# A change to a kernel

A Trainium2 kernel in raw Bass. Each change is traced through the code before it is run; then its result is given, and at the end why.

## The inputs

From the reference program:

~~~python
kernel_name = 'mk_metaformer_d4_conv_nchw512_r4_a529e8'
~~~

The reference program's inputs, by name, type and shape:

~~~text
x: float32 [4, 128, 16, 16]
L0_conv_w_top: float32 [16, 128, 1, 1]
L0_conv_b_top: float32 [16]
L0_conv_w_center: float32 [16, 128, 1, 1]
L0_conv_b_center: float32 [16]
L0_conv_w_bottom: float32 [128, 128, 3, 3]
L0_conv_b_bottom: float32 [128]
L0_conv_w_out: float32 [128, 128, 3, 3]
L0_conv_b_out: float32 [128]
L0_ffn_gate_w: float32 [1, 128, 8]
L0_ffn_experts: float32 [8, 128, 128]
L1_conv_K_w: float32 [49, 128]
L1_conv_K_b: float32 [49]
L1_conv_conv0_w: float32 [128, 128]
L1_conv_conv0_b: float32 [128]
L1_conv_ln_w: float32 [128, 7, 7]
L1_conv_ln_b: float32 [128, 7, 7]
L1_conv_conv1_w: float32 [128, 128]
L1_conv_conv1_b: float32 [128]
L1_ffn_Wg: float32 [128, 8]
L1_ffn_W1: float32 [8, 128, 512]
L1_ffn_W2: float32 [8, 512, 128]
L2_conv_w_offset: float32 [3, 1, 3]
L2_conv_w_deform: float32 [1, 1, 3]
L2_conv_b_deform: float32 [1]
L2_ffn_Wg: float32 [128, 8]
L2_ffn_W1: float32 [8, 128, 512]
L2_ffn_b1: float32 [8, 512]
L2_ffn_W2: float32 [8, 512, 128]
L2_ffn_b2: float32 [8, 128]
L3_conv_conv_w: float32 [128, 1, 1, 1]
L3_conv_scale: float32 [1]
L3_conv_wf: float32 [1]
L3_ffn_w1: float32 [8, 128, 256]
L3_ffn_b1: float32 [8, 256]
L3_ffn_w2: float32 [8, 256, 128]
L3_ffn_b2: float32 [8, 128]
L3_ffn_wg: float32 [128, 8]
L3_ffn_bg: float32 [8]
~~~

## The kernel

This version passes the check below. Parts that the changes do not touch are left out, as marked.

~~~python
from contextlib import ExitStack
import numpy as np
import concourse.bass as bass
from concourse import mybir
F32 = mybir.dt.float32
F32R = mybir.dt.float32r
BF16 = mybir.dt.bfloat16
ALU = mybir.AluOpType
ACT = mybir.ActivationFunctionType
AX = mybir.AxisListType
C = 128
B = 4
SIDE = 16
PIX = SIDE * SIDE
N = B * PIX
HALF = N // 2
TT = N // C
PAD = SIDE + 2
PAB = 16
E = 8
TOPK0 = N // B // E
KW = 7
KK = KW * KW
POOL_T = 5
TH = 0.01
SALIENCY_AREA = 56 * 56
BIG = 3.0e38
GRID = SIDE + KW // 2
FREQ = (GRID * GRID - 1) // 2
QF = -(-(1 + 3 * FREQ) // C)
PARAM = {}
for _name, _cols in [
    ("b_bottom", 1), ("b_out", 1), ("b_top", 1), ("b_center", 1), ("w_top", PAB), ("w_center", PAB),
    ("gate_w", E), ("K_w", KK), ("K_b", 1), ("conv0_w", C), ("conv0_b", 1), ("ln_w", KK), ("ln_b", KK),
    ("conv1_w", C), ("conv1_b", C), ("Wg1", E), ("w_offset", 9), ("w_deform", 3), ("b_deform", 1),
    ("Wg2", E), ("L2_b1", E * 4), ("L2_b2", E), ("conv_w", C), ("scale", 1), ("wf", 1),
    ("wg3", E), ("bg3", E), ("L3_b1", E * 2), ("L3_b2", E),
]:
    PARAM[_name] = (sum(c for _, c in PARAM.values()), _cols)
PARAM_COLS = sum(c for _, c in PARAM.values())
CONST = {}
for _name, _cols in [("center", C), ("mean", C), ("eps6", 1), ("eps5", 1), ("ident", C), ("ones", C),
                     ("minus_i", 1), ("shift", 3 * C), ("base", 3 * C)]:
    CONST[_name] = (sum(c for _, c in CONST.values()), _cols)
NORM_CONSTS = CONST["ident"][0]
CONST_COLS = sum(c for _, c in CONST.values())
UNITS = 2 * E
MOE = [
    dict(layer=1, ln=3, q=4, act="Silu", router="Wg1", b1=None, b2=None),
    dict(layer=2, ln=5, q=4, act="Gelu", router="Wg2", b1="L2_b1", b2="L2_b2"),
    dict(layer=3, ln=7, q=2, act="Relu", router="wg3", b1="L3_b1", b2="L3_b2"),
]
START_CLOCK = 7
STAGGERED = (1, 7)
LN_EPS = ["eps6", "eps5"] * 4
SIGNALS = [
    "x0_loaded", "x1_loaded", "params_loaded", "norm_consts_loaded", "consts_loaded", "wb_loaded", "wo_loaded", "we_loaded", "dft_loaded", "rows_stored", "scores0_in", "scores1_in",
    "moe1_loaded", "moe2_loaded", "moe3_loaded", "stored",
    "borders_zero", "quiet_zero", "wb_split", "wo_split", "we_split", "pool_step",
    "centered", "squared", "variance", "log_var", "rstd", "normed", "norm_hi", "norm_lo",
    "dve_step",
    "proj_done", "top_ready", "center_ready", "scores_done", "score_max", "max_turned", "max_diag", "max_spread",
    "neg_max", "exp_done", "exp_summed", "exp_recip",
    "bottom_done", "bottom_biased", "bottom_turned", "bottom_ready", "mixed", "mix_added", "mix_hi", "mix_lo",
    "out_conv_done", "x1_ready",
    "gates_done", "expert_out", "expert_kept", "sink_in", "sink_sum", "plan_turned", "plan_ready",
    "gate_ready", "gated", "gated_sum", "pool_gated", "pool_sum",
    "picked", "picked_turned", "combined", "combined_turned", "x2_ready",
    "keys_done", "key_max", "key_exp", "key_diag", "key_turned", "key_ready", "img_turned", "img_ready_act", "img_ready_dve",
    "filt_done", "filt_in", "filt0_done", "stat_in", "stat_sum", "filt_rstd_ln", "filt_rstd", "filt_act", "filt1_done", "filt1_ready",
    "img_freq", "img_freq_kept", "filt_freq", "freq_mult", "img_back", "x3_ready",
    "pooled_in", "offset_done", "pos_ready", "dist_done", "hat_ready", "deform_done", "deform_exp", "x5_ready",
    "alpha_in", "one_added", "sal_done", "sal_rectified", "sal_ready", "sal_sig", "x7_ready",
    "logits_done", "exp_in", "exp_out", "routed", "route_turned", "rows_ready",
    "w1_split", "w2_high", "w2_split", "hidden_sums", "bias_kept", "hidden", "hidden_hi_act", "hidden_hi_dve", "hidden_lo", "part_sums", "scaled",
    "state_added",
]
def metaformer(nc, dram, out):
    ctx = ExitStack()
    with ctx:
        def sb(name, shape, dt=F32, scope=ctx):
            return scope.enter_context(nc.sbuf_tensor(name, shape, dt))
        s = {name: ctx.enter_context(nc.semaphore(name)) for name in SIGNALS}
        x = sb("x", [C, N])
        xn = sb("xn", [C, N])
        xh = sb("xh", [C, N], F32R)
        xl = sb("xl", [C, N], F32R)
        sq = sb("sq", [C, N])
        rstd = sb("rstd", [C, N])
        par = sb("par", [C, PARAM_COLS])
        cst = sb("cst", [C, CONST_COLS])
        quiet = sb("quiet", [C, 512], BF16)
        wa = sb("wa", [C, E, 1024])
        wb = sb("wb", [C, E, 1024])
        dft_x = sb("dft_x", [C, 2, QF * C])
        dft_k = sb("dft_k", [KK, QF * C])
        dft_o = sb("dft_o", [C, QF, PIX])
        shiftw = sb("shiftw", [C, 3, C])
        small = sb("small", [C, 1024])
        ps = ctx.enter_context(nc.psum_tensor("ps", [C, 8, 512], F32))
        with ExitStack() as scope:
            xp = sb("xp", [C, B, PAD, PAD], scope=scope)
            xph = sb("xph", [C, B, PAD, PAD], F32R, scope)
            xpl = sb("xpl", [C, B, PAD, PAD], F32R, scope)
            yp = sb("yp", [C, B, PAD, PAD], scope=scope)
            w33 = sb("w33", [C, 2, 9 * C], scope=scope)
            w33h = sb("w33h", [C, 2, 9 * C], F32R, scope)
            w33l = sb("w33l", [C, 2, 9 * C], F32R, scope)
            expo = sb("expo", [C, B, 2, PIX], scope=scope)
# ... lines 110 to 130 left out
        with ExitStack() as scope:
            hid = sb("hid", [C, 2, 4, 512], scope=scope)
            hidh = sb("hidh", [C, 2, 4, 512], F32R, scope)
            hidl = sb("hidl", [C, 2, 4, 512], F32R, scope)
            rows = sb("rows", [E, N], scope=scope)
            scores_all = sb("scores_all", [C, 2, N], scope=scope)
            wst_h = sb("wst_h", [C, 2, 1024], F32R, scope)
            wst_l = sb("wst_l", [C, 2, 1024], F32R, scope)
        parts = rstd
        at = [0]
        def piece(cols, rows=C):
            at[0] += cols
            assert at[0] <= 1024
            return small[0:rows, at[0] - cols:at[0]]
# ... lines 145 to 153 left out
        def p(name, rows=C):
            at0, cols = PARAM[name]
            return par[0:rows, at0:at0 + cols]
        def k(name, rows=C):
            at0, cols = CONST[name]
            return cst[0:rows, at0:at0 + cols]
        ident = k("ident")
        def half(t, h):
            return t[:, h * HALF:(h + 1) * HALF]
        def bank(n, rows=C, cols=512, first=0):
            return ps[0:rows, n, first:first + cols]
        def f32(t):
            return t.bitcast(F32)
        def tiles(t):
            return t.rearrange("p (t e) -> p t e", e=E)
        def over(t, n):
            return t.unsqueeze(2).to_broadcast([t.shape[0], t.shape[1], n])
        def again(t, n):
            return t.unsqueeze(1).to_broadcast([t.shape[0], n, t.shape[1]])
        def inside(t, b):
            return t[:, b, 1:1 + SIDE, 1:1 + SIDE]
        def x_ready(eng, version, h):
            if version == 0:
                eng.wait_ge(s[f"x{h}_loaded"], 16)
            elif version in (4, 6, 8):
                eng.wait_ge(s["state_added"], UNITS * (version // 2 - 1) - 1 + h)
            else:
                eng.wait_ge(s[f"x{version}_ready"], h + 1)
        def wait_count(eng, name, value):
            if not isinstance(value, int) or value > 0:
                eng.wait_ge(s[name], value)
        CHUNKS = [sum(MOE[j]["q"] for j in range(m)) * UNITS for m in range(3)]
        block = ctx.enter_context(nc.Block())
        @block.sync
        def _(sp):
            def load_scores(m, e, q):
                sp.dma_start(scores_all[:, q, :], dram["rows"][m, bass.ds(e, 1), :].to_broadcast([C, N])).then_inc(s[f"scores{q}_in"], 16)
            def spread_scores(m):
                sp.wait_ge(s["rows_ready"], 2 * m + 2)
                sp.dma_start(dram["rows"][m], rows[:]).then_inc(s["rows_stored"], 16)
                sp.wait_ge(s["rows_stored"], 16 * (m + 1))
                for q in range(2):
                    wait_count(sp, "scaled", UNITS * m + 2 * (q - 1))
                    load_scores(m, q, q)
                with sp.Fori(0, E // 2 - 1) as i:
                    for q in range(2):
                        sp.wait_ge(s["scaled"], i * 4 + (UNITS * m + 2 * (q + 1)))
                        load_scores(m, i * 2 + (q + 2), q)
            sp.dma_start(cst[:, 0:NORM_CONSTS], dram["consts"][:, 0:NORM_CONSTS]).then_inc(s["norm_consts_loaded"], 16)
            for h in range(2):
                sp.dma_start(half(x, h).rearrange("p (b n) -> p b n", b=2),
                             dram["x"][2 * h:2 * h + 2].rearrange("b c n -> c b n")).then_inc(s[f"x{h}_loaded"], 16)
            sp.dma_start(par[:], dram["params"]).then_inc(s["params_loaded"], 16)
            sp.dma_start(w33[:, 0], dram["w_bottom"]).then_inc(s["wb_loaded"], 16)
            sp.dma_start(cst[:, NORM_CONSTS:], dram["consts"][:, NORM_CONSTS:]).then_inc(s["consts_loaded"], 16)
            sp.dma_start(w33[:, 1], dram["w_out"]).then_inc(s["wo_loaded"], 16)
            sp.dma_start(we[:], dram["w_experts"]).then_inc(s["we_loaded"], 16)
            sp.dma_start(wa[:], dram["moe1"]).then_inc(s["moe1_loaded"], 16)
            sp.dma_start(dft_x[:], dram["dft_x"]).then_inc(s["dft_loaded"], 16)
            sp.dma_start(dft_k[:], dram["dft_k"]).then_inc(s["dft_loaded"], 16)
            sp.dma_start(dft_o[:], dram["dft_o"]).then_inc(s["dft_loaded"], 16)
            sp.wait_ge(s["x2_ready"], 2)
            sp.dma_start(wb[:], dram["moe2"]).then_inc(s["moe2_loaded"], 16)
            spread_scores(0)
            sp.wait_ge(s["w2_split"], E)
            sp.dma_start(wa[:, :, 0:512], dram["moe3"]).then_inc(s["moe3_loaded"], 16)
            spread_scores(1)
            spread_scores(2)
            for h in range(2):
                x_ready(sp, 8, h)
                sp.dma_start(out[2 * h:2 * h + 2].rearrange("b c n -> c b n"),
                             half(x, h).rearrange("p (b n) -> p b n", b=2)).then_inc(s["stored"], 16)
            sp.wait_ge(s["stored"], 32)
        @block.gpsimd
        def _(pool):
# ... lines 229 to 231 left out
            def split(hi, lo, src, done, n):
                pool.tensor_copy(hi, src).then_inc(s["pool_step"], 1)
                pool.wait_ge(s["pool_step"], n)
                pool.tensor_tensor(lo, src, f32(hi), ALU.subtract).then_inc(done, 1)
# ... lines 236 to 253 left out
            for m, spec in enumerate(MOE):
                src = wb if spec["layer"] == 2 else wa
                unit0 = UNITS * m
                if m == 0:
                    x_ready(pool, 2, 1)
                pool.wait_ge(s[f"moe{spec['layer']}_loaded"], 16)
                def split_half(e, q, first, done):
                    at0, at1 = first * spec["q"] * C, (first + 1) * spec["q"] * C
                    pool.tensor_copy(wst_h[:, q, at0:at1], src[:, e, at0:at1])
                    pool.drain()
                    pool.tensor_tensor(wst_l[:, q, at0:at1], src[:, e, at0:at1], f32(wst_h[:, q, at0:at1]),
                                       ALU.subtract).then_inc(s[done], 1)
                def split_first(e, q):
                    wait_count(pool, "hidden_sums", e * (2 * spec["q"]) + (CHUNKS[m] - 2 * spec["q"]))
                    split_half(e, q, 0, "w1_split")
                def split_second(e, q, high_by_act=False):
                    if high_by_act:
                        at0, at1 = spec["q"] * C, 2 * spec["q"] * C
                        pool.tensor_tensor(wst_l[:, q, at0:at1], src[:, e, at0:at1], f32(wst_h[:, q, at0:at1]),
                                           ALU.subtract).then_inc(s["w2_split"], 1)
                        return
                    wait_count(pool, "part_sums", e * 2 + (unit0 - 2))
                    split_half(e, q, 1, "w2_split")
                def add_parts(e, halves=(0, 1), high_by_act=False):
                    for h in halves:
                        if high_by_act and h == 1:
                            pool.wait_ge(s["w2_high"], e + 1)
                        pool.wait_ge(s["scaled"], e * 2 + (unit0 + h + 1))
                        pool.tensor_tensor(half(x, h), half(x, h), half(parts, h), ALU.add).then_inc(s["state_added"], 1)
                for q in range(2):
                    split_first(q, q)
                    split_second(q, q)
                with pool.Fori(0, E // 2 - 1) as i:
                    for q in range(2):
                        split_first(i * 2 + (q + 2), q)
                        add_parts(i * 2 + q, high_by_act=spec["layer"] == 3)
                        split_second(i * 2 + (q + 2), q, spec["layer"] == 3)
                add_parts(E - 2)
                add_parts(E - 1, halves=(0,))
        @block.tensor
        def _(pe):
            def mm3(o, wh, wl, xhi, xlo, start=True, stop=True):
                pe.matmul(o, wh, xhi, start=start, stop=False)
                pe.matmul(o, wl, xhi, start=False, stop=False)
                return pe.matmul(o, wh, xlo, start=False, stop=stop)
            def center(n, h):
                x_ready(pe, n, h)
                pe.matmul(bank(h), k("center"), half(x, h), start=True, stop=True).then_inc(s["centered"], 1)
            def variance(n, h):
                pe.wait_ge(s["squared"], 2 * n + h + 1)
                pe.matmul(bank(2 + h), k("mean"), half(sq, h), start=True, stop=True).then_inc(s["variance"], 1)
            def norm(n):
                if n in STAGGERED:
                    for h in range(2):
                        if (n, h) != (1, 0):
                            center(n, h)
                            variance(n, h)
                else:
                    for h in range(2):
                        center(n, h)
                    for h in range(2):
                        variance(n, h)
            def keep_clock(n, b):
                for _ in range(n):
                    pe.matmul(bank(b), quiet[:, 0:C], quiet[:], start=True, stop=True)
            pe.wait_ge(s["quiet_zero"], 1)
            keep_clock(START_CLOCK, 7)
            pe.wait_ge(s["norm_consts_loaded"], 16)
            norm(0)
            pe.wait_ge(s["params_loaded"], 16)
            for h in range(2):
                pe.wait_ge(s["normed"], h + 1)
                window = xp[:, 2 * h:2 * h + 2, 1:1 + SIDE, 1:1 + SIDE]
                for w, b0 in (("w_top", 0), ("w_center", 2)):
                    pe.matmul(bank(b0 + h, PAB), p(w), window, start=True, stop=True).then_inc(s["proj_done"], 1)
            def conv33(which, hi, lo, hi_done, lo_done, n0, done, halves=(0, 1), between={}):
                for h in halves:
                    pe.wait_ge(hi_done, n0 + h + 1)
                    pe.wait_ge(lo_done, n0 + h + 1)
                    for t in range(9):
# ... lines 334 to 337 left out
                        wl = w33l[:, which, t * C:(t + 1) * C]
                        win = (slice(None), slice(2 * h, 2 * h + 2), slice(dy, dy + SIDE), slice(dx, dx + SIDE))
                        last = mm3(bank(4 + h), wh, wl, hi[win], lo[win], start=(t == 0), stop=(t == 8))
                    last.then_inc(done, 1)
            def scores(b):
                pe.wait_ge(s["top_ready"], b // 2 + 1)
                pe.wait_ge(s["center_ready"], b // 2 + 1)
                if b == 0:
                    pe.wait_ge(s["top_ready"], 2)
                    pe.wait_ge(s["center_ready"], 2)
                for j in range(2):
                    last = pe.matmul(bank(b, cols=PIX, first=j * PIX), top[:, b * PIX + j * C:b * PIX + (j + 1) * C],
                                     cen[:, b * PIX:(b + 1) * PIX], start=True, stop=True)
                last.then_inc(s["scores_done"], 1)
            def turn_max():
                pe.wait_ge(s["consts_loaded"], 16)
                pe.wait_ge(s["score_max"], B)
                pe.transpose(bank(6, B, C), mx, ident).then_inc(s["max_turned"], 1)
            def spread_max():
                pe.wait_ge(s["max_diag"], 1)
                pe.matmul(bank(6, cols=B, first=256), k("ones", B), mxd, start=True, stop=True).then_inc(s["max_spread"], 1)
            pe.wait_ge(s["wb_split"], 1)
            conv33(0, xph, xpl, s["norm_hi"], s["norm_lo"], 0, s["bottom_done"],
                   between={**{(0, 3 + b): lambda b=b: scores(b) for b in range(B)}, (1, 0): turn_max, (1, 1): spread_max})
            pe.wait_ge(s["neg_max"], 1)
            for t in range(TT):
                if t % 4 == 0:
                    pe.wait_ge(s["bottom_biased"], t // 4 + 1)
                last = pe.transpose(bank(6 + t // 4, cols=C, first=t % 4 * C), bot[:, t * C:(t + 1) * C], ident)
                if t % 4 == 3:
                    last.then_inc(s["bottom_turned"], 1)
# ... lines 369 to 371 left out
            for b in range(B):
                for par_ in range(2):
                    for j in range(2):
                        last = pe.matmul(bank(6 + b // 2, cols=C, first=(b % 2) * PIX + par_ * C),
                                         expo[:, b, j, par_::2], bot_t[:, 2 * b + j, :], start=(j == 0), stop=(j == 1))
                last.then_inc(s["mixed"], 1)
            def gates(h):
                pe.wait_ge(s["normed"], 3 + h)
                if h == 0:
                    pe.wait_ge(s["x1_ready"], 1)
                for t in range(4 * h, 4 * h + 4):
                    last = pe.matmul(bank(4, cols=E, first=t * E), xn[:, t * C:(t + 1) * C], p("gate_w"), start=True, stop=True)
                return last
            pe.wait_ge(s["wo_split"], 1)
# ... lines 386 to 395 left out
            def expert_rows(n):
                t, g = divmod(n, 2)
                if n >= 4:
                    pe.wait_ge(s["expert_kept"], n - 3)
                o = bank(ring[n % 4])
                cols, ecols = slice(t * C, (t + 1) * C), slice(g * 512, (g + 1) * 512)
                pe.matmul(o, xh[:, cols], weh[:, ecols], start=True, stop=False)
                pe.matmul(o, xh[:, cols], wel[:, ecols], start=False, stop=False)
                pe.matmul(o, xl[:, cols], weh[:, ecols], start=False, stop=True).then_inc(s["expert_out"], 1)
# ... lines 405 to 414 left out
            for e in range(E):
                if e == E - 1:
                    pe.wait_ge(s["picked"], 1)
                    for t in range(TT):
                        last = pe.transpose(bank(4, cols=E, first=64 + t * E), picked[:, t * C:(t + 1) * C], ident[0:E, 0:E])
                    last.then_inc(s["picked_turned"], 1)
                pe.wait_ge(s["gated"], e + 1)
# ... lines 422 to 425 left out
            for t in range(TT):
                if t % 4 == 0:
                    pe.wait_ge(s["combined"], 1 + t // 2)
                last = pe.transpose(bank(6 + t // 4, cols=C, first=t % 4 * C), sq[:, t * C:(t + 1) * C], ident)
                if t % 4 == 3:
                    last.then_inc(s["combined_turned"], 1)
# ... lines 432 to 436 left out
            for t in range(TT):
                last = pe.transpose(bank(6 + t // 4, cols=C, first=t % 4 * C), xn[:, t * C:(t + 1) * C], ident)
                if t % 4 == 3:
                    last.then_inc(s["img_turned"], 1)
            def img_pieces(*numbers):
                for n in numbers:
                    q, j = divmod(n, 2)
                    if n == 8:
                        pe.wait_ge(s["img_freq_kept"], 1)
                    ins = pe.matmul(bank(q % 4), dft_x[:, j, q * C:(q + 1) * C],
                                    img_t.rearrange("p (b j) c -> p j b c", j=2)[:, j], start=(j == 0), stop=(j == 1))
                    if j == 1:
                        ins.then_inc(s["img_freq"], 1)
            keep_clock(3, 3)
            pe.wait_ge(s["img_ready_act"], 1)
# ... lines 452 to 455 left out
            for t in range(TT):
                last = pe.matmul(bank(4, cols=KK, first=t * KK), keye[:, t * C:(t + 1) * C], key_d[:, t // 2, :],
                                 start=True, stop=True)
            last.then_inc(s["key_turned"], 1)
            img_pieces(1)
            pe.wait_ge(s["key_ready"], 1)
            for b in range(B):
                for j in range(2):
                    last = pe.matmul(bank(5, cols=KK, first=b * KK), img_t[:, 2 * b + j, :], key_t[:, 2 * b + j, :],
                                     start=(j == 0), stop=(j == 1))
            last.then_inc(s["filt_done"], 1)
# ... lines 467 to 470 left out
            for i, numbers in enumerate([(3,), (4, 5)]):
                img_pieces(*numbers)
                pe.wait_ge(s["stat_in"], i + 1)
                pe.matmul(bank(7, cols=B, first=B * i), k("ones"), st, start=True, stop=True).then_inc(s["stat_sum"], 1)
            img_pieces(6, 7)
            pe.wait_ge(s["filt_act"], 1)
# ... lines 477 to 482 left out
            def filt_freq(q):
                if q >= 3:
                    pe.wait_ge(s["freq_mult"], q - 2)
                pe.matmul(bank(fring[q % 3]), dft_k[:, q * C:(q + 1) * C], filt_t[:], start=True, stop=True).then_inc(s["filt_freq"], 1)
            filt_freq(0)
            filt_freq(1)
            pe.wait_ge(s["img_freq_kept"], QF)
            for q in range(QF):
                if q + 2 < QF:
                    filt_freq(q + 2)
                pe.wait_ge(s["freq_mult"], q + 1)
                for b in range(B):
                    last = pe.matmul(bank(b, cols=PIX), prod_f[:, q, b * C:(b + 1) * C], dft_o[:, q, :],
                                     start=(q == 0), stop=(q == QF - 1))
                    if q == QF - 1 and b % 2:
                        last.then_inc(s["img_back"], 1)
            def mixture(m):
                spec = MOE[m]
                q_n, n = spec["q"], spec["ln"]
                sets = 4 // q_n
                norm(n)
                keep_clock(5, 7)
                for h in range(2):
                    pe.wait_ge(s["normed"], 2 * n + h + 1)
                    for t in range(4 * h, 4 * h + 4):
                        last = pe.matmul(bank(4, cols=E, first=t * E), xn[:, t * C:(t + 1) * C], p(spec["router"]),
                                         start=True, stop=True)
                last.then_inc(s["logits_done"], 1)
                def front(e, h, q, peeled=False):
                    if h == 0:
                        pe.wait_ge(s["w1_split"], e + (E * m + 1))
                    for f in range(q_n):
                        if not peeled and (sets == 1 or not isinstance(e, int) or e > 0):
                            wait_count(pe, "hidden", e * (2 * q_n) + (CHUNKS[m] + q_n * (h - sets) + f + 1))
                        mm3(bank(h % sets * q_n + f), wst_h[:, q, f * C:(f + 1) * C], wst_l[:, q, f * C:(f + 1) * C],
                            half(xh, h), half(xl, h)).then_inc(s["hidden_sums"], 1)
                def back(e, h, q):
                    wait_count(pe, "scaled", e * 2 + (UNITS * m + h - (3 if m else 1)))
                    if h == 0:
                        pe.wait_ge(s["w2_split"], e + (E * m + 1))
                    for f in range(q_n):
                        pe.wait_ge(s["hidden_lo"], e * (2 * q_n) + (CHUNKS[m] + q_n * h + f + 1))
                        first = (q_n + f) * C
                        last = mm3(bank(6 - 2 * q + h), wst_h[:, q, first:first + C], wst_l[:, q, first:first + C],
                                   hidh[:, h, f, :], hidl[:, h, f, :], start=(f == 0), stop=(f == q_n - 1))
                    last.then_inc(s["part_sums"], 1)
                def expert(e, q):
                    front(e, 1, q)
                    back(e, 0, q)
                    front(e + 1, 0, 1 - q)
                    back(e, 1, q)
                pe.wait_ge(s["norm_hi"], 4 + 2 * m + 1)
                pe.wait_ge(s["norm_lo"], 4 + 2 * m + 1)
                front(0, 0, 0, peeled=True)
                pe.wait_ge(s["norm_hi"], 4 + 2 * m + 2)
                pe.wait_ge(s["norm_lo"], 4 + 2 * m + 2)
                front(0, 1, 0)
                pe.wait_ge(s["routed"], m + 1)
                for t in range(TT):
                    last = pe.transpose(bank(4 + t // 4, E, C, t % 4 * C), wgt[:, t * E:(t + 1) * E], ident)
                    if t % 4 == 3:
                        last.then_inc(s["route_turned"], 1)
                back(0, 0, 0)
                front(1, 0, 1)
                pe.wait_ge(s["rows_ready"], 2 * m + 2)
                back(0, 1, 0)
                with pe.Fori(0, E // 2 - 1) as i:
                    for q in range(2):
                        expert(i * 2 + (1 + q), 1 - q)
                front(E - 1, 1, 1)
                back(E - 1, 0, 1)
                back(E - 1, 1, 1)
            mixture(0)
            norm(4)
            keep_clock(10, 7)
            for b in range(B):
                if b % 2 == 0:
                    pe.wait_ge(s["pooled_in"], b // 2 + 1)
                    if b:
                        pe.wait_ge(s["normed"], 10)
                pe.matmul(bank(b if b in (0, 3) else 7 - b, cols=3 * C), spread[:, b, :], shiftw.rearrange("p k i -> p (k i)"),
                          start=True, stop=True).then_inc(s["offset_done"], 1)
            for b in range(B):
                keep_clock(3, 7)
                pe.wait_ge(s["hat_ready"], b + 1)
                for j in range(3):
                    last = pe.matmul(bank(2 - b // 2, cols=1, first=b), hat[:, 3 * b + j, :], wpool[:, 3 * b + j:3 * b + j + 1],
                                     start=(j == 0), stop=(j == 2))
                if b % 2:
                    last.then_inc(s["deform_done"], 1)
            keep_clock(3, 7)
            mixture(1)
            norm(6)
            keep_clock(10, 7)
            for b in range(B):
                if b == 2:
                    keep_clock(1, 7)
                if b % 2 == 0:
                    pe.wait_ge(s["alpha_in"], b // 2 + 1)
                last = pe.matmul(bank(b // 2, cols=PIX, first=b % 2 * PIX), spread[:, b, :],
                                 xn[:, b * PIX:(b + 1) * PIX], start=True, stop=True)
                if b % 2:
                    last.then_inc(s["sal_done"], 1)
            keep_clock(4, 7)
            mixture(2)
        @block.scalar
        def _(act):
            def norm(n, split=None):
                if n == 0:
                    act.wait_ge(s["norm_consts_loaded"], 16)
                if n in (0, 4, 6):
                    act.preload_act_table_set("natural_log_exp_and_others")
                def square(h):
                    act.wait_ge(s["centered"], 2 * n + h + 1)
                    act.activation(half(sq, h), bank(h), ACT.Square).then_inc(s["squared"], 1)
                def inverse_root(h, between=None):
                    act.wait_ge(s["variance"], 2 * n + h + 1)
                    act.activation(half(rstd, h), bank(2 + h), ACT.Ln, bias=k(LN_EPS[n])).then_inc(s["log_var"], 1)
                    if between:
                        between()
                    act.wait_ge(s["log_var"], 2 * n + h + 1)
                    act.activation(half(rstd, h), half(rstd, h), ACT.Exp, scale=-0.5).then_inc(s["rstd"], 1)
                def high_part(h):
                    if split is not None:
                        act.wait_ge(s["normed"], 2 * n + h + 1)
                        act.activation(half(xh, h), half(xn, h), ACT.Copy).then_inc(s["norm_hi"], 1)
                if n == 1:
                    for h in range(2):
                        square(h)
                        inverse_root(h)
                        high_part(h)
                elif n in STAGGERED:
                    square(0)
                    if n == 7:
                        act.preload_act_table_set("natural_log_exp_and_others")
                    inverse_root(0, between=lambda: square(1))
                    high_part(0)
                    inverse_root(1)
                    high_part(1)
                else:
                    for work in (square, inverse_root, high_part):
                        for h in range(2):
                            work(h)
# ... lines 626 to 633 left out
            def bottom_bias(h):
                act.wait_ge(s["bottom_done"], h + 1)
                act.activation(half(bot, h), bank(4 + h), ACT.Identity, bias=p("b_bottom")).then_inc(s["bottom_biased"], 1)
# ... lines 637 to 667 left out
            for q in range(QF):
                act.wait_ge(s["img_freq"], q + 1)
                act.activation(img_f[:, q, :], bank(q % 4), ACT.Copy).then_inc(s["img_freq_kept"], 1)
                if q == 2:
                    act.wait_ge(s["stat_sum"], 2)
                    act.activation(st, bank(7, cols=B, first=B), ACT.Ln, bias=k("eps5"), scale=1.0 / (C * KK)).then_inc(s["filt_rstd_ln"], 1)
                    act.wait_ge(s["filt_rstd_ln"], 1)
                    act.activation(st, st, ACT.Exp, scale=-0.5).then_inc(s["filt_rstd"], 1)
            def mixture(m):
                spec = MOE[m]
                q_n, n = spec["q"], spec["ln"]
                func = {"Silu": ACT.Silu, "Gelu": ACT.Gelu, "Relu": ACT.Relu}[spec["act"]]
                norm(n, split=1)
                def route_exp():
                    act.wait_ge(s["exp_in"], m + 1)
                    act.activation(ew, lg2, ACT.Exp).then_inc(s["exp_out"], 1)
                if spec["act"] != "Relu":
                    route_exp()
                def hidden(e, h, after_first=None):
                    if spec["b1"] and h == 0:
                        act.wait_ge(s["hidden"], e * (2 * q_n) + CHUNKS[m])
                        act.activation(bias1[:, 0:q_n], p(spec["b1"]).rearrange("p (e f) -> p e f", f=q_n)[:, e, :],
                                       ACT.Copy).then_inc(s["bias_kept"], 1)
                        act.wait_ge(s["bias_kept"], e + (E * (m - 1) + 1))
                    wait_count(act, "part_sums", e * 2 + (UNITS * m + h - 1))
                    for f in range(q_n):
                        chunk = e * (2 * q_n) + (CHUNKS[m] + q_n * h + f + 1)
                        act.wait_ge(s["hidden_sums"], chunk)
                        bias = 0.0
                        if spec["b1"]:
                            bias = bias1[:, f:f + 1]
                        act.activation(hid[:, h, f, :], bank(h % (4 // q_n) * q_n + f), func, bias=bias).then_inc(s["hidden"], 1)
                        if f == 0 and after_first:
                            after_first()
                        if f % 2 == 0:
                            act.wait_ge(s["hidden"], chunk)
                            act.activation(hidh[:, h, f, :], hid[:, h, f, :], ACT.Copy).then_inc(s["hidden_hi_act"], 1)
                hidden(0, 0, after_first=route_exp if spec["act"] == "Relu" else None)
                hidden(0, 1)
                if spec["layer"] == 3:
                    for h in range(2):
                        act.wait_ge(s["route_turned"], 2 * m + h + 1)
                        act.activation(half(rows, h), bank(4 + h, E), ACT.Copy).then_inc(s["rows_ready"], 1)
                def second_high(e, q):
                    at0, at1 = q_n * C, 2 * q_n * C
                    act.wait_ge(s["part_sums"], e * 2 + (UNITS * m - 2))
                    act.activation(wst_h[:, q, at0:at1], wa[:, e, at0:at1], ACT.Copy).then_inc(s["w2_high"], 1)
                with act.Fori(0, E // 2 - 1) as i:
                    for q in range(2):
                        for h in range(2):
                            hidden(i * 2 + (1 + q), h)
                        if spec["layer"] == 3:
                            second_high(i * 2 + (2 + q), q)
                for h in range(2):
                    hidden(E - 1, h)
            mixture(0)
            norm(4)
            def gate_exp(h):
                act.wait_ge(s["deform_done"], h + 1)
                act.activation(gate4[:, 2 * h:2 * h + 2], bank(2 - h, cols=2, first=2 * h), ACT.Exp, bias=neg_b,
                               scale=-1.0).then_inc(s["deform_exp"], 1)
            for b in range(B):
# ... lines 730 to 747 left out
        def _(dve):
            steps = [0]
            def step(ins):
                steps[0] += 1
                ins.then_inc(s["dve_step"], 1)
                dve.wait_ge(s["dve_step"], steps[0])
            def norm(n, split=None):
                if n in STAGGERED:
                    for h in range(2):
                        norm_half(n, h)
                        norm_low(n, h, split)
                    return
                for h in range(2):
                    norm_half(n, h)
                if split is not None:
                    for h in range(2):
                        norm_low(n, h, split)
            def norm_half(n, h):
                dve.wait_ge(s["rstd"], 2 * n + h + 1)
                if n == 0:
                    dve.wait_ge(s["borders_zero"], 1)
                    dve.tensor_tensor(xp[:, 2 * h:2 * h + 2, 1:1 + SIDE, 1:1 + SIDE],
                                      bank(h).rearrange("p (b y x) -> p b y x", b=2, y=SIDE),
                                      half(rstd, h).rearrange("p (b y x) -> p b y x", b=2, y=SIDE),
                                      ALU.mult).then_inc(s["normed"], 1)
                else:
                    dve.tensor_tensor(half(xn, h), bank(h), half(rstd, h), ALU.mult).then_inc(s["normed"], 1)
            def norm_low(n, h, split):
                dve.wait_ge(s["norm_hi"], split + h + 1)
                dve.wait_ge(s["normed"], 2 * n + h + 1)
                dve.tensor_tensor(half(xl, h), half(xn, h), f32(half(xh, h)), ALU.subtract).then_inc(s["norm_lo"], 1)
# ... lines 779 to 794 left out
            dve.wait_ge(s["max_spread"], 1)
            dve.tensor_copy(nmx, bank(6, cols=B, first=256)).then_inc(s["neg_max"], 1)
            dve.wait_ge(s["consts_loaded"], 16)
            dve.wait_ge(s["params_loaded"], 16)
# ... lines 799 to 815 left out
            for b in range(B):
                dve.wait_ge(s["mixed"], b // 2 * 2 + 2)
                dve.scalar_tensor_tensor(inside(yp, b), bank(6 + b // 2, cols=PIX, first=b % 2 * PIX).rearrange("p (y x) -> p y x", y=SIDE),
                                         rs[:, b:b + 1], inside(xp, b), ALU.mult, ALU.add).then_inc(s["mix_added"], 1)
                if b % 2:
# ... lines 821 to 860 left out
            dve.wait_ge(s["picked_turned"], 1)
            step(dve.tensor_scalar(pick_w, bank(4, cols=64, first=64), 0.0, None, ALU.is_lt))
            step(dve.tensor_reduce(cnt, tiles(pick_w), AX.X, ALU.add))
            step(dve.tensor_tensor(pick_w, pick_w, share, ALU.mult))
# ... lines 865 to 880 left out
            for h in range(2):
                ims = slice(2 * h, 2 * h + 2)
                dve.wait_ge(s["keys_done"], h + 1)
                step(dve.tensor_reduce(kmx[:, ims], bank(4 + h, KK).rearrange("p (b n) -> p b n", b=2), AX.X, ALU.max))
# ... lines 885 to 895 left out
            def flat(t):
                return t.rearrange("p b k -> p (b k)")
# ... lines 898 to 922 left out
            def mixture(m):
                spec = MOE[m]
                q_n, n = spec["q"], spec["ln"]
                def front(e, h, chunks=range(q_n)):
                    for f in chunks:
                        pair = e * q_n + (CHUNKS[m] // 2 + (q_n * h + f) // 2 + 1)
                        if f % 2 == 1:
                            dve.wait_ge(s["hidden"], e * (2 * q_n) + (CHUNKS[m] + q_n * h + f + 1))
                            dve.tensor_copy(hidh[:, h, f, :], hid[:, h, f, :]).then_inc(s["hidden_hi_dve"], 1)
                            dve.wait_ge(s["hidden_hi_dve"], pair)
                        else:
                            dve.wait_ge(s["hidden_hi_act"], pair)
                        dve.tensor_tensor(hidl[:, h, f, :], hid[:, h, f, :], f32(hidh[:, h, f, :]),
                                          ALU.subtract).then_inc(s["hidden_lo"], 1)
                norm(n, split=4 + 2 * m)
                dve.wait_ge(s["logits_done"], m + 1)
                if spec["layer"] == 3:
                    step(dve.tensor_tensor(tiles(lg), tiles(bank(4, cols=64)), again(p("bg3"), TT), ALU.add))
                else:
                    step(dve.tensor_copy(lg, bank(4, cols=64)))
                def largest():
                    for t in range(TT):
                        last = dve.max(tops[:, t * E:(t + 1) * E], lg[:, t * E:(t + 1) * E])
                        if t < TT - 1:
                            last.then_inc(s["dve_step"], 1)
                            steps[0] += 1
                    step(last)
                if spec["layer"] == 2:
                    step(dve.tensor_reduce(m8, tiles(lg), AX.X, ALU.max))
                else:
                    largest()
                first = m8 if spec["layer"] == 2 else tiles(tops)[:, :, 0]
                dve.tensor_tensor(tiles(lg2), tiles(lg), over(first, E), ALU.subtract).then_inc(s["exp_in"], 1)
                if spec["layer"] == 2:
                    dve.wait_ge(s["exp_out"], m + 1)
# ... lines 958 to 968 left out
                dve.wait_ge(s["exp_out"], m + 1)
                values = lg if spec["layer"] == 2 else ew
                step(dve.scalar_tensor_tensor(wgt, oh1, BIG, values, ALU.is_equal, ALU.mult))
                step(dve.tensor_reduce(r8, tiles(wgt), AX.X, ALU.add))
# ... lines 973 to 975 left out
                dve.tensor_tensor(tiles(wgt), tiles(wgt), over(r8b, E), ALU.mult).then_inc(s["routed"], 1)
                front(0, 0, range(q_n // 2))
                if spec["layer"] != 3:
                    for h in range(2):
                        dve.wait_ge(s["route_turned"], 2 * m + h + 1)
                        dve.tensor_copy(half(rows, h), bank(4 + h, E)).then_inc(s["rows_ready"], 1)
                front(0, 0, range(q_n // 2, q_n))
                def back(e, h, q, loads):
                    score = scores_all[:, q, :]
                    unit = e * 2 + (UNITS * m + h + 1)
                    dve.wait_ge(s["part_sums"], unit)
                    dve.wait_ge(s[f"scores{q}_in"], loads)
                    wait_count(dve, "state_added", e * 2 + (UNITS * m + h - 1))
                    if spec["b2"]:
                        dve.scalar_tensor_tensor(half(parts, h), bank(6 - 2 * q + h), p(spec["b2"])[:, bass.ds(e, 1)], half(score, h),
                                                 ALU.add, ALU.mult).then_inc(s["scaled"], 1)
                    else:
                        dve.tensor_tensor(half(parts, h), bank(6 - 2 * q + h), half(score, h), ALU.mult).then_inc(s["scaled"], 1)
                def expert(e, q, loads):
                    front(e, 1)
                    back(e, 0, q, loads)
                    front(e + 1, 0)
                    back(e, 1, q, loads)
                loads0 = 16 * (E // 2 * m + 1)
                front(0, 1)
                front(1, 0)
                back(0, 0, 0, loads0)
                back(0, 1, 0, loads0)
                with dve.Fori(0, E // 2 - 1) as i:
                    expert(i * 2 + 1, 1, i * 16 + loads0)
                    expert(i * 2 + 2, 0, i * 16 + (loads0 + 16))
                loads = 16 * (E // 2) * (m + 1)
                front(E - 1, 1)
                back(E - 1, 0, 1, loads)
                back(E - 1, 1, 1, loads)
                dve.wait_ge(s["scaled"], UNITS * (m + 1))
                dve.wait_ge(s["state_added"], UNITS * (m + 1) - 1)
                dve.tensor_tensor(half(x, 1), half(x, 1), half(parts, 1), ALU.add).then_inc(s["state_added"], 1)
            def norm_and_pool(n, h):
                norm_half(n, h)
                dve.wait_ge(s["normed"], 2 * n + h + 1)
                step(dve.tensor_reduce(pool4[:, 2 * h:2 * h + 2], half(xn, h).rearrange("p (b n) -> p b n", b=2), AX.X, ALU.add))
                return pool4[:, 2 * h:2 * h + 2], spread[:, 2 * h:2 * h + 2, :]
            mixture(0)
            for h in range(2):
                pooled, spread_h = norm_and_pool(4, h)
                step(dve.tensor_scalar(pooled, pooled, 1.0 / PIX, None, ALU.mult))
                dve.tensor_copy(spread_h, over(pooled, C)).then_inc(s["pooled_in"], 1)
                step(dve.tensor_tensor(wpool[:, 6 * h:6 * h + 6].rearrange("p (b k) -> p b k", b=2), over(pooled, 3),
                                       again(p("w_deform"), 2), ALU.mult))
            for b in range(B):
                dve.wait_ge(s["offset_done"], b + 1)
                seg = pos[:, 3 * b:3 * b + 3, :].rearrange("p a c -> p (a c)")
                step(dve.tensor_tensor(seg, bank(b if b in (0, 3) else 7 - b, cols=3 * C), k("base"), ALU.add))
                dve.tensor_scalar(seg, seg, 0.0, C - 1.0, ALU.max, ALU.min).then_inc(s["pos_ready"], 1)
            for h in range(2):
                dve.wait_ge(s["deform_exp"], h + 1)
                g = gate4[:, 2 * h:2 * h + 2]
                step(dve.tensor_scalar(g, g, 1.0, None, ALU.add))
                step(dve.reciprocal(g, g))
                for b in (2 * h, 2 * h + 1):
                    cols = slice(b * PIX, (b + 1) * PIX)
                    last = dve.scalar_tensor_tensor(x[:, cols], xn[:, cols], gate4[:, b:b + 1], x[:, cols], ALU.mult, ALU.add)
                last.then_inc(s["x5_ready"], 1)
            mixture(1)
            for h in range(2):
                pooled, spread_h = norm_and_pool(6, h)
                step(dve.tensor_scalar(pooled, pooled, 1.0 / SALIENCY_AREA, 1.0 / C, ALU.mult, ALU.mult))
                dve.tensor_tensor(spread_h, over(pooled, C), again(p("conv_w"), 2), ALU.mult).then_inc(s["alpha_in"], 1)
            for h in range(2):
                dve.wait_ge(s["sal_rectified"], h + 1)
# ... lines 1047 to 1052 left out
def constants():
    cols = {
        "center": np.eye(C) - 1.0 / C, "mean": np.full((C, C), 1.0 / C), "ident": np.eye(C), "ones": np.ones((C, C)),
        "shift": np.concatenate([np.eye(C, k=1 - d) for d in range(3)], 1),
        "base": np.broadcast_to((np.arange(C)[None, :] + np.arange(3)[:, None] - 1).reshape(-1), (C, 3 * C)),
        "minus_i": -np.arange(C)[:, None],
        "eps6": np.full((C, 1), 1e-6), "eps5": np.full((C, 1), 1e-5),
# ... lines 1060 to 1071 left out
    pad = QF * C - 1 - 3 * FREQ
    def rows(first, a, b, c):
        n = first.shape[0]
        return np.concatenate([first, a, b, c, np.zeros((n, pad))], 1)
    to_x = rows(np.ones((PIX, 1)), ar + ai, ar, ai)
    to_k = rows(np.ones((KK, 1)), br, bi - br, br + bi)
    re, im = 2 * ar, 2 * ai
    back = rows(np.ones((PIX, 1)), re + im, im, -re).T / GRID ** 2
    f32 = np.float32
    return {
        "consts": packed,
        "dft_x": np.ascontiguousarray(to_x.reshape(2, C, QF * C).transpose(1, 0, 2)).astype(f32),
        "dft_k": np.ascontiguousarray(to_k).astype(f32),
        "dft_o": np.ascontiguousarray(back.reshape(QF, C, PIX).transpose(1, 0, 2)).astype(f32),
    }
def laid_out(a):
    def col(v, rows=C):
        m = np.zeros((C, v.shape[-1] if v.ndim > 1 else 1), np.float32)
        m[:v.shape[0]] = v.reshape(v.shape[0], -1)
        return m
    def every(v):
        v = np.asarray(v).reshape(1, -1)
        return np.broadcast_to(v, (C, v.shape[1]))
# ... lines 1095 to 1109 left out
    def experts(w1, w2, q):
        return np.concatenate([w1.transpose(1, 0, 2), w2.reshape(E, q, C, C).transpose(2, 0, 1, 3).reshape(C, E, q * C)], 2)
# ... lines 1112 to 1121 left out
def kernel(**inputs):
# ... lines 1123 to 1127 left out
    for name, v in given.items():
        v = np.ascontiguousarray(v)
        arrays[f"in_{name}"] = v
        dram[name] = nc.dram_tensor(f"in_{name}", v.shape, mybir.dt.from_np(v.dtype), kind="ExternalInput").ap()
    dram["rows"] = nc.dram_tensor("rows_scratch", (len(MOE), E, N), F32, kind="Internal").ap()
    out = nc.dram_tensor("out_0", (B, C, PIX), F32, kind="ExternalOutput").ap()
# ... lines 1134 to 1137 left out
~~~

## The check

Each version is built for the chip and then run in the instruction-level simulator with its race detector on. The run must end, and the outputs must be finite and agree with the reference within bounds. A version can fail by a data race, a semaphore race, a deadlock, NaN or inf, wrong values, a read of memory that it has not written, or a refusal by the build. The simulator fills memory that was never written with NaN and refuses most reads of bytes that still belong to an earlier tile. The race detector takes semaphore waits and drains, with what follows from them, as order. Queue order serves between TensorE's matmuls and transposes, except in the row-tile case below; on another engine it does not order a compute instruction's write after an earlier compute instruction's read, whatever the distance. It also counts as data races, when nothing orders them, two engines on one PSUM bank and 32-partition quadrant, reads included; two matmuls from different row tiles of one tiling mode into one bank and quadrant; and two Pool instructions in which different Q7 cores both read or both write the same 16 partitions, the cores being counted from each operand's start partition. A wait on an engine's compute instruction covers its earlier compute instructions. Most reads of SBUF or PSUM bytes last written under another tensor's name are refused, padding included.

## Change 1, to the kernel above

~~~diff
--- before.py
+++ after.py
@@ -52,6 +52,7 @@
 ]
 START_CLOCK = 7
 STAGGERED = (1, 7)
+LAST_COLUMNS = (slice(0, HALF // 2), slice(HALF // 2, HALF))
 LN_EPS = ["eps6", "eps5"] * 4
 SIGNALS = [
     "x0_loaded", "x1_loaded", "params_loaded", "norm_consts_loaded", "consts_loaded", "wb_loaded", "wo_loaded", "we_loaded", "dft_loaded", "rows_stored", "scores0_in", "scores1_in",
@@ -73,7 +74,7 @@
     "alpha_in", "one_added", "sal_done", "sal_rectified", "sal_ready", "sal_sig", "x7_ready",
     "logits_done", "exp_in", "exp_out", "routed", "route_turned", "rows_ready",
     "w1_split", "w2_high", "w2_split", "hidden_sums", "bias_kept", "hidden", "hidden_hi_act", "hidden_hi_dve", "hidden_lo", "part_sums", "scaled",
-    "state_added",
+    "state_added", "last_sums", "last_scaled", "last_added",
 ]
 def metaformer(nc, dram, out):
     ctx = ExitStack()
@@ -289,7 +290,6 @@
                         add_parts(i * 2 + q, high_by_act=spec["layer"] == 3)
                         split_second(i * 2 + (q + 2), q, spec["layer"] == 3)
                 add_parts(E - 2)
-                add_parts(E - 1, halves=(0,))
         @block.tensor
         def _(pe):
             def mm3(o, wh, wl, xhi, xlo, start=True, stop=True):
@@ -516,16 +516,21 @@
                             wait_count(pe, "hidden", e * (2 * q_n) + (CHUNKS[m] + q_n * (h - sets) + f + 1))
                         mm3(bank(h % sets * q_n + f), wst_h[:, q, f * C:(f + 1) * C], wst_l[:, q, f * C:(f + 1) * C],
                             half(xh, h), half(xl, h)).then_inc(s["hidden_sums"], 1)
-                def back(e, h, q):
+                def back(e, h, q, columns=(slice(0, HALF),)):
                     wait_count(pe, "scaled", e * 2 + (UNITS * m + h - (3 if m else 1)))
                     if h == 0:
                         pe.wait_ge(s["w2_split"], e + (E * m + 1))
-                    for f in range(q_n):
-                        pe.wait_ge(s["hidden_lo"], e * (2 * q_n) + (CHUNKS[m] + q_n * h + f + 1))
-                        first = (q_n + f) * C
-                        last = mm3(bank(6 - 2 * q + h), wst_h[:, q, first:first + C], wst_l[:, q, first:first + C],
-                                   hidh[:, h, f, :], hidl[:, h, f, :], start=(f == 0), stop=(f == q_n - 1))
-                    last.then_inc(s["part_sums"], 1)
+                    for cols in columns:
+                        o = bank(6 - 2 * q + h)
+                        if cols is not columns[-1]:
+                            pe.wait_ge(s["scaled"], UNITS * (m + 1) - 3)
+                            o = bank(6)
+                        for f in range(q_n):
+                            pe.wait_ge(s["hidden_lo"], e * (2 * q_n) + (CHUNKS[m] + q_n * h + f + 1))
+                            first = (q_n + f) * C
+                            last = mm3(o[:, cols], wst_h[:, q, first:first + C], wst_l[:, q, first:first + C],
+                                       hidh[:, h, f, cols], hidl[:, h, f, cols], start=(f == 0), stop=(f == q_n - 1))
+                        last.then_inc(s["part_sums" if cols is columns[-1] else "last_sums"], 1)
                 def expert(e, q):
                     front(e, 1, q)
                     back(e, 0, q)
@@ -551,7 +556,7 @@
                         expert(i * 2 + (1 + q), 1 - q)
                 front(E - 1, 1, 1)
                 back(E - 1, 0, 1)
-                back(E - 1, 1, 1)
+                back(E - 1, 1, 1, LAST_COLUMNS)
             mixture(0)
             norm(4)
             keep_clock(10, 7)
@@ -1007,10 +1012,29 @@
                 loads = 16 * (E // 2) * (m + 1)
                 front(E - 1, 1)
                 back(E - 1, 0, 1, loads)
-                back(E - 1, 1, 1, loads)
-                dve.wait_ge(s["scaled"], UNITS * (m + 1))
-                dve.wait_ge(s["state_added"], UNITS * (m + 1) - 1)
-                dve.tensor_tensor(half(x, 1), half(x, 1), half(parts, 1), ALU.add).then_inc(s["state_added"], 1)
+                dve.wait_ge(s["state_added"], UNITS * (m + 1) - 2)
+                dve.wait_ge(s["scaled"], UNITS * (m + 1) - 1)
+                dve.tensor_tensor(half(x, 0), half(x, 0), half(parts, 0), ALU.add).then_inc(s["state_added"], 1)
+                for cols in LAST_COLUMNS:
+                    last = cols is LAST_COLUMNS[-1]
+                    if last:
+                        dve.wait_ge(s["part_sums"], UNITS * (m + 1))
+                    else:
+                        dve.wait_ge(s["last_sums"], m + 1)
+                    sums, part = bank(5 if last else 6)[:, cols], half(parts, 1)[:, cols]
+                    weight, state = half(scores_all[:, 1, :], 1)[:, cols], half(x, 1)[:, cols]
+                    if spec["b2"]:
+                        ins = dve.scalar_tensor_tensor(part, sums, p(spec["b2"])[:, E - 1:E], weight, ALU.add, ALU.mult)
+                    else:
+                        ins = dve.tensor_tensor(part, sums, weight, ALU.mult)
+                    if last:
+                        ins.then_inc(s["scaled"], 1)
+                        dve.wait_ge(s["scaled"], UNITS * (m + 1))
+                        dve.wait_ge(s["last_added"], m + 1)
+                    else:
+                        ins.then_inc(s["last_scaled"], 1)
+                        dve.wait_ge(s["last_scaled"], m + 1)
+                    dve.tensor_tensor(state, state, part, ALU.add).then_inc(s["state_added" if last else "last_added"], 1)
             def norm_and_pool(n, h):
                 norm_half(n, h)
                 dve.wait_ge(s["normed"], 2 * n + h + 1)
~~~

### Trace

1. The hunks in order.
 - A constant `LAST_COLUMNS` holds two slices, 0:256 and 256:512 (HALF is 512).
 - `SIGNALS` gains `last_sums`, `last_scaled`, `last_added`.
 - Pool loses `add_parts(E - 1, halves=(0,))`: its `scaled` wait, its add into x half 0, its `state_added` increment.
 - PE `back` gains a column loop. Every piece but the last goes to bank 6 after a `scaled` wait and signals `last_sums`.
 - PE's final `back(E - 1, 1, 1)` passes `LAST_COLUMNS`.
 - DVE replaces its last `back` and last add with an add into x half 0, then per piece a scale from bank 6 or 5 and an add into x half 1.

2. Python and shapes. `cols is not columns[-1]` compares identity. The default tuple has one slice, so ordinary calls skip the new wait, write `bank(6 - 2 * q + h)[:, 0:512]` and increment `part_sums`, as before. In the final call, piece 0 is `bank(6)[:, 0:256]` with `hidh[:, 1, f, 0:256]`, and piece 1 is `bank(5)[:, 256:512]` with columns 256:512. The output and moving operand both have 256 columns, within one bank. The list had 130 semaphores and now has 133, under the 256 on the core, of which some are reserved.

3. Does splitting break accumulation? Each piece runs f=0..q_n-1 with `start=(f == 0)`, three matmuls each. Piece 0 opens and ends in bank 6 before piece 1 opens bank 5. The Trainium skill's PSUM page says a first matmul clears the bits of its own bank only, so neither group disturbs the other. Both groups sum the same terms as the undivided one.

4. Who last read bank 6 before piece 0 writes it? `6 - 2q + h = 6` needs q=0, h=0, and the last such expert is e=6, DVE unit 12+16m+1 = 13+16m. PE waits `scaled >= UNITS * (m + 1) - 3`, which is 13, 29, 45 for m=0, 1, 2. That is exactly the reader. Unit 14 reads bank 7 and unit 15 reads bank 4, so a DVE read still in flight is in another bank.

5. Bank 5 for piece 1: its last reader is e=5, h=1, unit 12+16m. The kept wait gives 14+1-1=14 for m=0 and 16m+12 for m=1, 2. Both reach it. While PE writes bank 5, DVE may read bank 6: different banks, no collision.

6. Could the new PE wait hang? DVE reaches unit 13+16m in its last `Fori` trip (i=2, `expert(6, 0)`), which needs only PE's `back(6, 0)`. PE has issued that earlier. `back(7, 0)` also precedes on PE. No cycle.

7. `state_added` counts. In mixture m, Pool adds units 1 to 14: `Fori` handles e=0..5 (12 increments) and `add_parts(E - 2)` two more. DVE waits `>= UNITS * (m + 1) - 2`, which is 14, 30, 46, then increments to 15, and its last add to 16. The consumers through `x_ready`: version 4 wants 15 and 16, version 6 wants 31 and 32, version 8 wants 47 and 48. All are reached, and value 15 now means x half 0 written by DVE, as wanted.
   Can Pool's next increment meet one of these waits first? Pool's first add of mixture m+1 waits `scaled >= 16(m+1)+1`, produced by DVE after its final add of m, and behind PE matmuls that waited on the normalised x. No.

8. DVE's half 0 add. It reads `parts` half 0, written by unit 15; `dve.wait_ge(s["scaled"], UNITS * (m + 1) - 1)` is 15+16m, so the write has completed. It reads and writes x half 0, last touched by Pool unit 13, under the wait of 14. Closed on both operands.

9. DVE piece 0. The removed `back` had three waits: `part_sums`, `scores1_in`, and `state_added >= 14+16m`.
   - Scores: `back(E - 1, 0, 1, loads)` already waits `scores1_in >= loads` on the whole row, buffer 1, and the pieces use `scores_all[:, 1, :]`.
   - `parts` half 1 was last read by Pool unit 14; the `state_added` wait stands before the pieces.
   - The sum: `last_sums >= m + 1`, one increment per mixture on the last matmul of f=q_n-1.
   The product increments `last_scaled`; the wait for m+1 precedes the add, which closes the read-after-write. The add's x columns were last written by Pool unit 14, covered too.

10. DVE piece 1. It waits `part_sums >= 16(m+1)`, scales from bank 5, increments `scaled` to 16(m+1), waits for that and for `last_added >= m + 1`, then adds and increments `state_added`. So 16(m+1) covers both column ranges of x half 1. For m=1 the bias is `p("L2_b2")[:, 7:8]`, a [128, 1] scalar. Each scale has one PSUM tensor input, and all operands start at partition 0, so the limits of the PSUM and Vector pages are kept.

11. Reuse after the mixture. `parts` is `rstd`. ACT's next write of half 0 follows `state_added` 15 through `centered`, `squared` and `variance`; half 1 follows 16. Both come after DVE's reads. DVE's later x5 update reads x that DVE itself wrote. DVE's `rstd` wait leads back through PE to `state_added`, so that is ordered.

12. Next writers of bank 6. After mixture 0, the offset matmul b=1 uses bank 7-1=6, behind `pooled_in >= 1`, issued by DVE after its bank 6 read. In mixtures 1 and 2, `back(0, 0, 0)` has a `scaled` wait of only 16m-3 (13, 29), older than the new read of bank 6. Does anything else cover it? PE has first waited `normed` for norm 5 or 7, and `hidden_lo`, both DVE signals after that read. Closed.

13. Early reuse of other inputs. ACT overwrites `hid`/`hidh` half 1 in mixture m+1 only after `part_sums >= 16(m+1)`, now attached to piece 1; PE's piece 0 precedes it. Pool's `split_second(1, 1)` waits the same value. `load_scores` into buffer 1 waits `scaled >= 16(m+1)`, on piece 1's product, which covers piece 0's. No reader of `part_sums` sees an extra increment.

14. Pool without its final wait. It goes on sooner to the next mixture's splits, guarded by `moe*_loaded`, `hidden_sums` (56 and 64 for m=1; 124 and 128 for m=2) and `part_sums` (14 and 16; 30 and 32). These count PE's reads of `wst_h`/`wst_l` directly, so none rested on the removed `scaled` wait.

15. Weighing. Parts of mixture are left out, but the changed regions are printed whole. No fault was found. The riskiest new access is PE's piece 0 write into bank 6 against DVE's read by unit 13+16m, closed by `pe.wait_ge(s["scaled"], UNITS * (m + 1) - 3)`. The bank's later reuse is closed by `pooled_in`, `normed` and `hidden_lo`. The forecast is that the run ends with the same values.

Verdict before the run: it passes the check (chance of passing: 92 in 100).

### Result

The version passed the check.

## Why change 1 passed

A near version failed with a data race:

~~~text
PsumBankConflict: PSUM bank conflict (core 0): DVE READ(ps) and the earlier PE WRITE(ps) both use PSUM bank 5, partitions 0-31, and nothing orders them: the earlier instruction is PE instruction #767 and engine DVE is only synchronized with PE instructions through #755.
Prior Instruction I-1389 :  PE Matmult out=[dt.float32@ps_set+2816:[[4096, 128], [1, 256]]] in=[dt.float32r@hidl_set+3840:[[4096, 128], [1, 256]], dt.float32r@wst_h_set+1920:[[2048, 128], [1, 128]]] start_tensor_calc=False stop_tensor_calc=True tile_size=(128, 128) tile_position=(0, 0)  update:S[part_sums]++1
[cut]
~~~

From that version to this one:

~~~diff
--- before.py
+++ after.py
@@ -522,8 +522,12 @@
                         pe.wait_ge(s["w2_split"], e + (E * m + 1))
                     for cols in columns:
+                        o = bank(6 - 2 * q + h)
+                        if cols is not columns[-1]:
+                            pe.wait_ge(s["scaled"], UNITS * (m + 1) - 3)
+                            o = bank(6)
                         for f in range(q_n):
                             pe.wait_ge(s["hidden_lo"], e * (2 * q_n) + (CHUNKS[m] + q_n * h + f + 1))
                             first = (q_n + f) * C
-                            last = mm3(bank(6 - 2 * q + h)[:, cols], wst_h[:, q, first:first + C], wst_l[:, q, first:first + C],
+                            last = mm3(o[:, cols], wst_h[:, q, first:first + C], wst_l[:, q, first:first + C],
                                        hidh[:, h, f, cols], hidl[:, h, f, cols], start=(f == 0), stop=(f == q_n - 1))
                         last.then_inc(s["part_sums" if cols is columns[-1] else "last_sums"], 1)
@@ -1018,5 +1022,5 @@
                     else:
                         dve.wait_ge(s["last_sums"], m + 1)
-                    sums, part = bank(6 - 2 + 1)[:, cols], half(parts, 1)[:, cols]
+                    sums, part = bank(5 if last else 6)[:, cols], half(parts, 1)[:, cols]
                     weight, state = half(scores_all[:, 1, :], 1)[:, cols], half(x, 1)[:, cols]
                     if spec["b2"]:
~~~

The easiest place to break was PSUM bank sharing while the last unit is pipelined. DVE scales piece 0 as soon as `last_sums` arrives, while PE is still issuing piece 1. The message states the rule: two engines on one bank and quadrant need an order, whichever columns they use. The Trainium skill's PSUM page says the same of the chip.

Here `o = bank(6)` holds piece 0 and bank 5 holds piece 1, and DVE reads `bank(5 if last else 6)`. Bank 6's earlier reader is expert 6, half 0, `scaled` unit 13+16m. PE waits for exactly that with `pe.wait_ge(s["scaled"], UNITS * (m + 1) - 3)`.

The near version put both pieces in bank 5. Its named PE write, #767, starts at 2816 = 5·512 + 256 and increments `part_sums`: the last matmul of piece 1. DVE was synchronized only through #755, twelve instructions earlier, which matches one piece of four chunks times three matmuls. The DVE read is likely the piece 0 scale after `last_sums`; the message does not give its id. What the `scaled` wait alone prevents is not run.

The trace in hindsight. Steps 4 and 5 decide it: separate banks, each with its old reader waited for.

Step 2 is false: "The list had 130 semaphores and now has 133". It had 128 and now has 131, still under the 256 on the core, of which some are reserved.

Step 6 is false in "needs only PE's `back(6, 0)`". DVE's `expert(6, 0)` first runs `front(6, 1)`, needing `hidden` and the high parts, and its `back` also waits on `scores0_in` and `state_added` at 11+16m. Its no-cycle finding stands: PE's matching `front(6, 1)` precedes the new wait, and Pool's additions reach that count.

The pass settles for the simulator the count of `state_added` and the later reuse of bank 6. No deciding step rests on left-out lines.

To carry over. When one PSUM result is split by columns so that VectorE drains one piece while TensorE computes the next, check that the pieces lie in different banks (or quadrants), and that waits or drains, with what follows from them, order the borrowed bank's last reader before the new write, for example a wait for its own count or that of a later compute instruction of the same engine.
